# A change to a kernel

A Trainium2 kernel in raw Bass. Each change is traced through the code before it is run; then its result is given, and at the end why.

## The inputs

The reference program's inputs, by name, type and shape:

~~~text
L0_attn_x: float32 [2, 1024, 256]
L0_attn_norm_w: float32 [256]
L0_attn_norm_b: float32 [256]
L0_attn_x_proj_w: float32 [256, 256]
L0_attn_dt_proj_w: float32 [256, 128]
L0_attn_dt_proj_b: float32 [256]
L0_attn_A_log: float32 [256, 64]
L0_attn_D_param: float32 [256]
L0_attn_out_proj_w: float32 [256, 256]
L0_ffn_gate_w: float32 [64, 256]
L0_ffn_gate_bias: float32 [64]
L0_ffn_w_up_shared: float32 [256, 512]
L0_ffn_w_down_shared: float32 [512, 256]
L0_ffn_w1_experts: float32 [64, 256, 128]
L0_ffn_w2_experts: float32 [64, 128, 256]
~~~

## The kernel

This version passes the check below. Parts that the changes do not touch are left out, as marked.

~~~python
import math
import numpy as np
import concourse.bass as bass
from concourse import mybir
from contextlib import ExitStack
P = 128
T = 2048
NBATCH = 2
L = T // NBATCH
D = 256
N = 64
RANK = 128
PERIOD = 64
EXPERTS, TOPK, GROUPS, TOPG = 64, 6, 8, 4
# ... lines 15 to 18 left out
TT = T // P
BLK = 8
CH = D // BLK
PAIRS = CH // 2
SL = NBATCH * PAIRS
GRP = 8
# ... lines 25 to 29 left out
PACE, LAG = 2.3, 3
MBUF = 3
NPAIR = 80
# ... lines 33 to 39 stand in the diff
SUB = 4
NPK = 4
NGS = 4
# ... lines 43 to 45 left out
assert LATE <= (BLK - 1) * SL + GSLEAD - 1 and NMT >= (T * TOPK + EXPERTS * (P - 1)) // P
PARTS = 3
# ... lines 48 to 51 left out
def state_space_and_experts(nc, x, xprojT, dtT, vecs, A_l, outT, gateT, gbias, w_up, w_down, w_exp, out):
    f32, bf16 = mybir.dt.float32, mybir.dt.bfloat16
    i32, u32 = mybir.dt.int32, mybir.dt.uint32
    ALU, ACT, AX = mybir.AluOpType, mybir.ActivationFunctionType, mybir.AxisListType
    ctx = ExitStack()
    with ctx:
        def sb(name, shape, dt=f32):
            return ctx.enter_context(nc.sbuf_tensor(name, shape, dt))
        def sem(name):
            return ctx.enter_context(nc.semaphore(name))
# ... lines 62 to 68 left out
        X = sb("X", [P, TT, D])
        XN = sb("XN", [P, TT, D])
        xnT = sb("xnT", [P, 2, T])
        vec = sb("vec", [P, 2, 4])
        wn = sb("wn", [P, TT, TOPK])
# ... lines 74 to 76 left out
        Aneg = sb("Aneg", [P, P + PAIRS])
        Acur = sb("Acur", [P, NBATCH, PAIRS])
        B2 = sb("B2", [P, T])
        CB = sb("CB", [P, NBATCH, PERIOD, 32])
        H = sb("H", [P, 2 * GRP, L])
        U = sb("U", [P, 4, L])
        GS = sb("GS", [P, 2, L])
        PK = sb("PK", [P, NPK, 512], bf16)
        sel = sb("sel", [P, SUB, P], bf16)
# ... lines 86 to 90 left out
        XT = sb("XT", [P, 2, 2, P])
        RL = sb("RL", [P, 2, P])
        AS = sb("AS", [P, 2, P])
        YO = sb("YO", [P, MBUF, 2, D])
        ps = ctx.enter_context(nc.psum_tensor("ps", [P, 8, 512], f32))
        xn2T = H[:, 0:4, :].rearrange("p (h b) t -> p h (b t)", h=2)
        dpre = H[:, 4:6, :].rearrange("p b t -> p (b t)")
        Wproj = H[:, 6, 0:768].rearrange("p (k m) -> p k m", k=2)
        Wdt = H[:, 6, 768:1024]
# ... lines 100 to 113 stand in the diff
        hid = [WE[:, 2, 0, :], WE[:, 2, 1, :], XG[:, 0, :, :].rearrange("p u d -> p (u d)"),
               XG[:, 1, :, :].rearrange("p u d -> p (u d)")]
        scaled = [XT[:, u, k, :] for u in range(2) for k in range(2)] + [RL[:, 0, :], RL[:, 1, :], AS[:, 0, :], AS[:, 1, :]]\
            + [YO[:, 0, u, k * P:(k + 1) * P] for u in range(2) for k in range(2)]
        wo = sb("wo", [P, 2, D])
        dwo = sb("dwo", [P, 2, D])
        yA = XN[:, 0:8, :].rearrange("p a d -> p (a d)").rearrange("p (b t) -> p b t", b=NBATCH)
        yT = X[:, :, :].rearrange("p a d -> p (a d)").rearrange("p (h b t) -> p h b t", h=2, b=NBATCH)
        sc = U[:, 2, :]
        scb = U[:, 0, :]
        ra = U[:, 1, :]
        rb = H[:, 7, :]
        OH = [H[:, 8 + k // 2, k % 2 * 512:(k % 2 + 1) * 512].bitcast(bf16) for k in range(TOPK)]
        pos = H[:, 11, :]
# ... lines 128 to 134 stand in the diff
        bias_b = setup[:, 128:192]
        pid = setup[:, 192:194]
        parity = setup[:, 330:332]
        sel_by_half = AS[:, :, :].rearrange("p u t -> p (u t)").bitcast(bf16).rearrange("p (j m) -> p j m", j=SUB)
        ltri = setup[:, 200:264].bitcast(bf16)
        onesb = setup[:, 264:328].bitcast(bf16)
# ... lines 141 to 143 left out
        rstd = sb("rstd", [P, 2, TT])
# ... lines 145 to 147 left out
        w_in = sem("w_in")
        bias_in = sem("bias_in")
# ... lines 150 to 156 left out
        zeros_stored = sem("zeros_stored")
        zero_set = sem("zero_set")
        consts = sem("consts")
# ... lines 160 to 162 left out
        xn_ready = sem("xn_ready")
        job_done = sem("job_done")
# ... lines 165 to 167 left out
        act_evac = sem("act_evac")
        dve_evac = sem("dve_evac")
        proj_mm = sem("proj_mm")
        a_exp = sem("a_exp")
        z_ready = sem("z_ready")
        exp_ready = sem("exp_ready")
# ... lines 174 to 176 left out
        first_t = sem("first_part_of_dt")
        first_g = sem("first_part_of_g")
        rest_t = sem("rest_of_dt")
        rest_g = sem("rest_of_g")
        second_t = sem("second_part_of_dt")
        second_g = sem("second_part_of_g")
        split_t = sem("split_of_dt")
        split_g = sem("split_of_g")
        xn2_ready = sem("xn2_ready")
        oh_sc = sem("oh_sc")
        wn_summed = sem("wn_summed")
        pos_ready = sem("pos_ready")
        parts_stored = sem("parts_stored")
        oh_ready = sem("oh_ready")
# ... lines 191 to 194 left out
        slots_ready = sem("slots_ready")
# ... lines 196 to 226 left out
        s_pk = [sem(f"parts_loaded{n}") for n in range(NPK)]
        s_gs = [sem(f"g_rows_loaded{n}") for n in range(NGS)]
        g_stored = sem("g_stored")
# ... lines 230 to 232 left out
        sel_ready = sem("sel_ready")
        sel_turned = sem("sel_turned")
# ... lines 235 to 308 left out
        def rows_in(s):
            return [(n // TOPK, n % TOPK) for n in range(rows_until(s - 1), rows_until(s))]
        def sums(t):
            return ps[:, 6, 0:D]
# ... lines 313 to 331 stand in the diff
            return sum(1 for _, _, c in JOBS[:n + 1] if c == JOBS[n][2])
        @block.sync
        def _(sp):
            xv = x.rearrange("(k p) d -> p k d", p=P)
            for c in range(4):
                sp.dma_start(X[:, 4 * c:4 * c + 4, :], xv[:, 4 * c:4 * c + 4, :]).then_inc(s_x[c], 16)
            sp.dma_start(vec[:, :, :], vecs).then_inc(w_in, 16)
            sp.dma_start(Wgate, gateT).then_inc(w_in, 16)
            sp.dma_start(Wproj, xprojT).then_inc(w_in, 16)
            sp.dma_start(Wdt, dtT).then_inc(w_in, 16)
            sp.dma_start(Aneg[:, 0:P], A_l).then_inc(w_in, 16)
# ... lines 343 to 345 left out
            sp.dma_start(bias_b, gbias.partition_broadcast(P)).then_inc(bias_in, 16)
# ... lines 347 to 349 left out
            def store_zeros(first, last):
                for c in range(first, last):
                    sp.dma_start(zr[:, 8 * c:8 * c + 8, :], zeros).then_inc(zeros_stored, 16)
            pad = pk_d.rearrange("s (c g a) t -> (s c) g a t", g=4, a=4)
            for c in range(4):
# ... lines 355 to 361 stand in the diff
                sub = q // (PAIRS // SUB) * (D // (2 * SUB)) + q % (PAIRS // SUB)
                sp.dma_start(PK[:, q % NPK, :],
                             pk_d[bass.ds(block_no * (PAIRS // SUB) + sub, 1)].rearrange("s (c r) t -> (s r) c t", r=16))\
                    .then_inc(s_pk[q % NPK], 16)
            def load_g(block_no, c):
                b, pair = c // PAIRS % NBATCH, c % PAIRS
                two_rows = g_d[bass.ds(block_no * CH + 2 * pair, 2), b, :]
                sp.dma_start(gslot[dma_slot(c)], two_rows.unsqueeze(0).broadcast_to((N, 2, L)))\
                    .then_inc(s_gs[dma_slot(c)], 16)
            def store_parts(q, kind, split, first, second):
                h, b = q // 2, q % 2
                sp.wait_ge(first, q + 1)
                sp.wait_ge(second, q + 1)
                sp.wait_ge(split, q + 1)
                for a in range(PARTS):
                    src = prt[q % 2][:, kind, :] if a == 2 else prt3[q % 2][:, 2 * kind + a, :]
                    dst = pk_d.rearrange("s (c k f a) t -> (s c) k f a t", k=2, f=2, a=4)
                    c0 = b * D + h * P
                    sp.dma_start(dst[c0:c0 + P, kind, :, a], src.rearrange("p (f t) -> p f t", f=2))\
# ... lines 381 to 395 stand in the diff
            for c in range(2):
                sp.dma_start(map_d[c * P:(c + 1) * P, :],
                             mapv[:, c:c + 1]).then_inc(map_stored, 16)
# ... lines 399 to 404 stand in the diff
                store_parts(q, 1, split_g, first_g, second_g)
            sp.wait_ge(parts_stored, 16 * 24)
            sp.wait_ge(g_stored, 16 * 4)
# ... lines 408 to 418 left out
            def store_group(F, blk, s):
                par = s // GRP % 2
                sp.wait_ge(y_evac, F + 1)
                b, half = (s // PAIRS), (s // GRP) % 2
# ... lines 423 to 427 left out
            def body(it, moe):
                for s in range(SL):
                    if it == 0 and s == 20:
                        sp.wait_ge(sh_copied, TT)
                        sp.dma_start(xs_d.rearrange("(k p) d -> p k d", p=P), X[:, :, :]).then_inc(xs_stored, 16)
                    if again_piece(it, s) is not None:
# ... lines 434 to 436 left out
                        sp.dma_start(XN[:, k, :], xs_d[k * P:(k + 1) * P, :]).then_inc(x_again, 16)
                    if it == PRE and s == 2 * FIRST - 4:
                        sp.wait_ge(scattered, 16 * TT * TOPK)
# ... lines 440 to 446 left out
                    if s % SUB == 0:
                        q = s // SUB + NPK - 1
                        if not beyond(it, q * SUB):
                            sp.wait_ge(dt_bcast, it * SL + (q - NPK + 1) * SUB + 1)
# ... lines 451 to 500 left out
            for k in range(TT):
                sp.wait_ge(out_ready, k + 1)
                sp.dma_start(out[k * P:(k + 1) * P, :], XN[:, k, :]).then_inc(s_os[k % 2], 16)
# ... lines 504 to 510 left out
        def _(pool):
            nc.gpsimd.memset(CB[:, :, :, :], 0.0).then_inc(zero_set, 1)
            nc.gpsimd.memset(ident[:, :], 0.0).then_inc(pchain, 1)
            nc.gpsimd.memset(sel_by_half, 0.0).then_inc(pchain, 1)
            pool.wait_ge(pchain, 1)
            nc.gpsimd.affine_select(out=ident[:, :], in_=ident[:, :], compare_op=ALU.not_equal, fill=1.0,
                                    base=0, pattern=[[-1, P]], channel_multiplier=1).then_inc(consts, 1)
            nc.gpsimd.memset(tri, 1.0).then_inc(pchain, 1)
            nc.gpsimd.memset(ltri, 1.0).then_inc(pchain, 1)
            nc.gpsimd.memset(onesb, 1.0).then_inc(consts, 1)
# ... lines 521 to 525 left out
            nc.gpsimd.iota(iota_e, pattern=[[1, EXPERTS]], base=0, channel_multiplier=0,
                           allow_small_or_imprecise_dtypes=True).then_inc(consts, 1)
            nc.gpsimd.iota(pid, pattern=[[P, 2]], base=0, channel_multiplier=1,
                           allow_small_or_imprecise_dtypes=True).then_inc(consts, 1)
            pool.wait_ge(pchain, 4)
            tv = tri.rearrange("p (g h) -> p g h", g=GROUPS)
            nc.gpsimd.affine_select(out=tv, in_=tv, compare_op=ALU.is_gt, fill=0.0, base=0,
                                    pattern=[[1, GROUPS], [-1, GROUPS]], channel_multiplier=0)\
                .then_inc(consts, 1)
            nc.gpsimd.affine_select(out=ltri, in_=ltri, compare_op=ALU.is_gt, fill=0.0, base=0,
                                    pattern=[[1, P]], channel_multiplier=-1).then_inc(consts, 1)
            pool.wait_ge(consts, 6)
            for a in range(PARTS):
                for g in range(4):
                    pool.wait_ge(sel_ready, 4 * a + g)
                    v = sel_by_half[32 * g:32 * g + 32, :, :].rearrange("p j (h n) -> p j h n", h=2)
                    nc.gpsimd.affine_select(out=v, in_=v, compare_op=ALU.not_equal, fill=1.0, base=-2 * SUB * a,
                                            pattern=[[-2, SUB], [-1, 2], [0, N]], channel_multiplier=1)\
                        .then_inc(sel_ready, 1)
            pool.wait_ge(sel_ready, 4 * PARTS)
            def scatter(n):
                k, t = n // TT, n % TT
                if t == 0:
                    pool.wait_ge(slots_ready, k + 1)
                pool.indirect_dma_start(xg_d, bass.IndirectOffsetOnAxis(ap=slot[:, k, t:t + 1].bitcast(u32), axis=0),
                                        XN[:, t, :], None).then_inc(scattered, 16)
            def body(it):
                for s in range(SL):
                    c = s + GLEAD
                    if not beyond(it, c) and on_gpsimd(it, c):
# ... lines 556 to 562 left out
                        nc.gpsimd.tensor_tensor(U[:, c % 4, :], rows, B2[:, b * L:(b + 1) * L],
                                                ALU.mult).then_inc(u_pool, 1)
# ... lines 565 to 580 left out
            def gather(n):
                t, k = n // TOPK, n % TOPK
                if t >= 3:
                    pool.wait_ge(rows_summed, t - 2)
                pool.indirect_dma_start(row(n), None, yg_d,
# ... lines 586 to 595 stand in the diff
            for n in range(AHEAD):
                scatter(n)
            for it in range(PRE):
                body(it)
            for it in range(PRE, BLK - 1):
                body(it)
            body(BLK - 1)
            for n in range(gathers_until(BLK * SL - 1), TT * TOPK):
# ... lines 604 to 634 stand in the diff
                    act.wait_ge(parts_stored, 16 * 12)
                nc.scalar.copy(prt3[q % 2][:, 2 * kind, :], upper(l_t[q % 2] if kind else z_t[q]))\
# ... lines 637 to 667 stand in the diff
            def shared_steps(first, last):
                for s in range(first, last):
                    q, i = s // 8, s % 8
                    bank = ps[:, shared_bank(s), :]
                    if i < 4:
                        n = 4 * q + i
                        act.wait_ge(up_mm, n + 1)
                        nc.scalar.activation(bank, bank, ACT.Relu).then_inc(up_relu, 1)
                        act.wait_ge(up_relu, n + 1)
                        nc.scalar.activation(hid[i], bank, ACT.Square).then_inc(up_sq, 1)
                    else:
                        t = 4 * q + i - 4
                        act.wait_ge(sh_mm, t + 1)
                        nc.scalar.copy(X[:, t, :], bank[:, 0:D]).then_inc(sh_copied, 1)
            shared_steps(0, SH_FIRST)
            for q in range(4):
                n = JN["prefix", q]
# ... lines 685 to 699 stand in the diff
            second_part(2, 0)
            second_part(3, 0)
            shared_steps(23, SH_LAST)
            second_part(2, 1)
            second_part(3, 1)
            def decay(it, c):
# ... lines 706 to 709 left out
                nc.scalar.activation(a_tile(c), a_tile(c), ACT.Exp, scale=Acur[:, b, pair:pair + 1]).then_inc(a_ready, 1)
            def turn(h, b, first, last):
                yv = (yT[:, h, b, :] if h else yA[:, b, :]).rearrange("p (r c) -> p c r", r=PERIOD)[:, first:last, :]
                zv = xnT[:, h, b * L:(b + 1) * L].rearrange("p (c r) -> p c r", r=PERIOD)[:, first:last, :]
                nc.scalar.copy(zv, yv).then_inc(y_turned, 1)
            def scale_ident(m):
                t, k = m // TOPK, m % TOPK
                if m == 0:
                    act.wait_ge(consts, 1)
                    act.wait_ge(slots_ready, TOPK)
# ... lines 720 to 725 left out
            def keep_sum(t):
                act.wait_ge(rows_summed, t + 1)
                nc.scalar.copy(XN[:, t, :], sums(t)).then_inc(comb, 1)
            def evac_group(F, par):
# ... lines 730 to 733 left out
                nc.scalar.copy(YS[:, par, :], ps[:, 7, 0:P]).then_inc(y_evac, 1)
            def body(it, moe):
                for s in range(SL):
# ... lines 737 to 755 left out
                    if taken is not None:
                        act.wait_ge(moe_T, taken + 1)
                        nc.scalar.copy(XT[:, :, :, :].rearrange("p u k t -> p (u k t)"), ps[:, 6, :]).then_inc(moe_xT, 1)
                    for k, c in copies(it, s):
# ... lines 760 to 762 left out
                        nc.scalar.copy(GS[:, act_slot(c), 512 * k:512 * k + 512], ps[:, 5, :]).then_inc(g_copied, 1)
# ... lines 764 to 778 left out
            def outputs(p):
                act.wait_ge(moe_L2, p + 2)
                act.wait_ge(s_mo[p % MBUF], p // MBUF * 16 + 16)
                nc.scalar.copy(YO[:, p % MBUF, :, :].rearrange("p u d -> p (u d)"), ps[:, 6, :]).then_inc(moe_out, 1)
# ... lines 783 to 799 left out
        def _(dve):
            count = [0]
            def link(ins):
                count[0] += 1
                ins.then_inc(chain, 1)
                dve.wait_ge(chain, count[0])
            V = nc.vector
            for k in range(TT):
                if k % 4 == 0:
                    dve.wait_ge(s_x[k // 4], 16)
                ins = V.bn_stats(st6[:, k, :], X[:, k, :])
                if k == TT - 1:
                    link(ins)
            for k in range(TT):
                ins = V.bn_aggr(mv[:, k, :], st6[:, k, :])
# ... lines 815 to 817 left out
            link(V.tensor_tensor(nwt[:, 0, :], nwt[:, 0, :], mv[:, :, 1], ALU.mult))
            V.tensor_scalar(rtmp[:, 1, :], nwt[:, 0, :], EPS, None, ALU.add).then_inc(stats_ready, 1)
            dve.wait_ge(sqrt_ready, 1)
            link(V.reciprocal(rstd[:, :, :], rstd[:, :, :]))
            link(V.tensor_tensor(nwt[:, :, :], rstd[:, :, :], rstd[:, :, :], ALU.mult))
            link(V.tensor_tensor(nwt[:, :, :], nwt[:, :, :], rtmp[:, :, :], ALU.mult))
            link(V.tensor_scalar(nwt[:, :, :], nwt[:, :, :], -0.5, 1.5, ALU.mult, ALU.add))
            link(V.tensor_tensor(rstd[:, :, :], rstd[:, :, :], nwt[:, :, :], ALU.mult))
# ... lines 826 to 851 stand in the diff
                    if q >= 2:
                        dve.wait_ge(second_g, q - 1)
                    link(V.tensor_scalar(u_t[b], e_t[q], 1.0, None, ALU.add))
                    link(V.scalar_tensor_tensor(u_t[b], u_t[b], -1.0, e_t[q], ALU.add, ALU.subtract))
                for q in two:
                    b = q % 2
                    dve.wait_ge(ln_ready, q + 1)
                    link(V.tensor_tensor(l_t[b], l_t[b], u_t[b], ALU.subtract))
                    V.scalar_tensor_tensor(z_t[q], z_t[q], 0.0, l_t[b], ALU.max, ALU.add).then_inc(dt_done, 1)
                    dve.wait_ge(dt_done, q + 1)
                for q in two:
# ... lines 863 to 869 stand in the diff
                    V.tensor_tensor(u_t[b], l_t[b], upper(l_t[b]), ALU.subtract).then_inc(rest_g, 1)
                if h:
# ... lines 872 to 894 stand in the diff
            V.memset(Aneg[:, P:], 0.0).then_inc(aneg_ready, 1)
            bc8 = lambda a: a.unsqueeze(2).broadcast_to((P, P, 8))
            link(V.tensor_reduce(g1, t8(scb), AX.X, ALU.max))
            link(V.tensor_tensor(t8(ra), t8(scb), bc8(g1), ALU.is_equal))
            V.tensor_reduce(g2, t8(ra), AX.X, ALU.add)
            link(V.scalar_tensor_tensor(rb, ra, -BIG, scb, ALU.mult, ALU.add))
            V.tensor_reduce(g3, t8(rb), AX.X, ALU.max)
# ... lines 902 to 920 left out
            for t in range(TT):
                ins = V.max(top[:, t, :], t64(scb)[:, t, :])
            link(ins)
            for t in range(TT):
                ins = V.max_index(idx[:, t, :], top[:, t, :], t64(scb)[:, t, :])
# ... lines 926 to 939 stand in the diff
            link(V.tensor_scalar(wsum, wsum, 1e-20, None, ALU.add))
            link(V.reciprocal(wsum, wsum))
            link(V.tensor_scalar(wsum, wsum, SCALE, None, ALU.mult))
            link(V.tensor_tensor(wn[:, :, :], wn[:, :, :], wsum.unsqueeze(2).broadcast_to((P, TT, TOPK)), ALU.mult))
            dve.wait_ge(act_evac, evac_no(JN["prefix", 3]))
            run = t64(rb)
            link(V.tensor_copy(run[:, 0, :], t64(tot)[:, 0, :]))
# ... lines 947 to 961 left out
            V.tensor_tensor(t64(pos), t64(pos), nt.unsqueeze(1).broadcast_to((P, TT, EXPERTS)), ALU.add).then_inc(pos_ready, 1)
# ... lines 963 to 970 left out
            for k in range(TOPK):
                link(V.tensor_tensor(weighted[k % 2], OH[k], pos, ALU.mult))
                link(summed(k, weighted[k % 2]))
                V.tensor_copy(slot[:, k, :], rc[:, 256 + 16 * k:272 + 16 * k]).then_inc(slots_ready, 1)
            dve.wait_ge(zeros_stored, 16 * (NXT // 8 + 4))
            for d2 in range(2):
                link(V.tensor_reduce(parity[:, d2:d2 + 1], ident[:, d2:P:2], AX.X, ALU.add))
            for b in range(2):
                n = JN["C", b]
                dve.wait_ge(job_done, n + 1)
                cv = CB[:, b, :, :].rearrange("p (j i) m -> p j (i m)", j=4)
                cp = ps[:, job_bank(n), 0:PERIOD].rearrange("p (j i) -> p j i", j=4)
# ... lines 983 to 988 stand in the diff
                b = c // PAIRS % NBATCH
                if two_g(it, c):
                    dve.wait_ge(g_bcast, 2 * by_vector(it, c) + 2)
                    V.tensor_tensor(U[:, c % 4, :].rearrange("p (a c) -> p a c", a=2), ps[:, 4:6, :],
                                    B2[:, b * L:(b + 1) * L].rearrange("p (a c) -> p a c", a=2), ALU.mult)\
                        .then_inc(g_used, 2)
                else:
                    dve.wait_ge(g_bcast, 2 * by_vector(it, c) + k + 1)
                    V.tensor_tensor(U[:, c % 4, 512 * k:512 * k + 512], ps[:, 4, :],
# ... lines 998 to 1006 stand in the diff
                    dve.wait_ge(y_filled, at_least_0(it * 4 + s // GRP - 1))
                if on_gpsimd(it, s):
                    dve.wait_ge(u_pool, by_gpsimd(it, s) + 3)
# ... lines 1010 to 1012 left out
                V.tensor_tensor_scan(H[:, (s // GRP % 2) * GRP + s % GRP, :],
                                     a_tile(s), U[:, s % 4, :], 0.0, ALU.mult, ALU.add).then_inc(scan_done, 1)
            def body(it, moe):
                for s in range(SL):
                    scan(it, s)
                    if not beyond(it, s + 1) and half_g(it, s + 1):
                        product(it, s + 1, 1)
# ... lines 1020 to 1027 stand in the diff
                body(it, False)
            for it in range(PRE, BLK - 1):
                body(it, True)
# ... lines 1031 to 1037 left out
        def _(pe):
            mm = nc.tensor.matmul
            def shared_step(s):
# ... lines 1041 to 1053 left out
                if i < 4:
                    for k in range(2):
                        ins = nc.tensor.matmul(o, wup[:, k, i * P:(i + 1) * P], xnT[:, k, 512 * q:512 * q + 512],
                                               start=(k == 0), stop=(k == 1))
                    ins.then_inc(up_mm, 1)
                else:
# ... lines 1060 to 1067 left out
                    ins = nc.tensor.matmul(o[:, 0:D], ident[:, :], X[:, t, :], start=False, stop=True)
                    ins.then_inc(sh_mm, 1)
            for n, (kind, q, _) in enumerate(JOBS):
                if (kind, q) == ("prefix", 0):
                    pe.wait_ge(wsh_in, 32)
                    pe.wait_ge(act_evac, evac_no(JN["B", 3]))
                    for s in range(SH_FIRST):
# ... lines 1075 to 1084 stand in the diff
                    src = XN if kind == "xnT" else XN2
                    h, g4 = q % 2, q // 2
                    pe.wait_ge(xn_ready if kind == "xnT" else xn2_ready, 4 * g4 + 4)
                    for j in range(4):
# ... lines 1089 to 1096 stand in the diff
                            ins = mm(bank[:, j * 64:(j + 1) * 64], xnT[:, k, t * P:(t + 1) * P], Wgate[:, k, :],
                                     start=(k == 0), stop=(k == 1))
# ... lines 1099 to 1105 stand in the diff
                            ins = mm(bank[:, 0:PERIOD], Wproj[:, k, m0:m0 + P], xn2T[:, k, q * L:q * L + PERIOD],
                                     start=(k == 0), stop=(k == 1))
                        else:
                            ins = mm(bank, Wproj[:, k, m0:m0 + P], xn2T[:, k, 512 * q:512 * q + 512],
                                     start=(k == 0), stop=(k == 1))
                elif kind == "dt":
                    h, tq = q // 4, q % 4
                    pe.wait_ge(act_evac, evac_no(JN["dpre", tq]))
# ... lines 1114 to 1128 stand in the diff
                hb = H[:, (s // GRP % 2) * GRP:(s // GRP % 2) * GRP + GRP, :]\
                    .rearrange("p g (c r) -> p g c r", r=PERIOD)
                if first == 0:
                    pe.wait_ge(scan_done, (F + 1) * GRP)
                    pe.wait_ge(y_evac, F)
                for i in range(first, last):
                    for j in range(4):
                        o = ps[32 * j:32 * j + 32, 7, 0:P].rearrange("p (g c) -> p g c", g=GRP)
                        ins = mm(o, CB[:, b, 16 * j + i, :], hb[:, :, :, 16 * j + i], start=(i == 0), stop=(i == 15))
                if last == 16:
                    ins.then_inc(y_filled, 1)
            def parts_for(it, c):
                q = c // SUB
                pe.wait_ge(s_pk[q % NPK], (it * (SL // SUB // NPK) + q // NPK + 1) * 16)
# ... lines 1143 to 1171 left out
            def body(it, moe):
                for s in range(SL):
# ... lines 1174 to 1190 left out
                    if middle is not None:
# ... lines 1192 to 1195 left out
                        for u in range(2):
                            for k in range(2):
                                ins = mm(ps[:, 4, u * P:(u + 1) * P], W1[:, middle % MBUF, u, k, :], XT[:, u, k, :],
                                         start=(k == 0), stop=(k == 1))
                        ins.then_inc(moe_L1, 1)
                    if taken is not None:
                        pe.wait_ge(s_mx[taken % MBUF], taken // MBUF * 16 + 16)
                        pe.wait_ge(moe_out, pairs_until(n - 2) + 2)
                        for k in range(4):
                            ins = nc.tensor.transpose(ps[:, 6, k * P:(k + 1) * P],
                                                      XG[:, taken % MBUF, k // 2, k % 2 * P:(k % 2 + 1) * P], ident[:, :])
                        ins.then_inc(moe_T, 1)
# ... lines 1208 to 1235 left out
            def second_layer(p, copied):
                pe.wait_ge(moe_sq, p + 1)
                pe.wait_ge(moe_xT, copied)
                for u in range(2):
                    ins = mm(ps[:, 6, u * D:(u + 1) * D], AS[:, u, :], W2[:, p % MBUF, u, :], start=True, stop=True)
# ... lines 1241 to 1300 left out
~~~

## The check

Each version is built for the chip and then run in the instruction-level simulator with its race detector on. The run must end, and the outputs must be finite and agree with the reference within bounds. A version can fail by a data race, a semaphore race, a deadlock, NaN or inf, wrong values, a read of memory that it has not written, or a refusal by the build. The simulator fills memory that was never written with NaN and refuses most reads of bytes that still belong to an earlier tile. The race detector takes semaphore waits and drains, with what follows from them, as order. Queue order serves between TensorE's matmuls and transposes, except in the row-tile case below; on another engine it does not order a compute instruction's write after an earlier compute instruction's read, whatever the distance. It also counts as data races, when nothing orders them, two engines on one PSUM bank and 32-partition quadrant, reads included; two matmuls from different row tiles of one tiling mode into one bank and quadrant; and two Pool instructions in which different Q7 cores both read or both write the same 16 partitions, the cores being counted from each operand's start partition. A wait on an engine's compute instruction covers its earlier compute instructions. Most reads of SBUF or PSUM bytes last written under another tensor's name are refused, padding included.

## Change 1, to the kernel above

~~~diff
--- before.py
+++ after.py
@@ -33,7 +33,7 @@
 SLOTS = SL // 2 * (BLK - 1 - PRE)
 REST = 14
 FIRST = 2
-AHEAD, PER_SCAN = 32, 2.4
+AHEAD, PER_SCAN = 48, 2.4
 NMT = 2 * NPAIR
 NXT = NMT
 DLEAD, GLEAD, ULEAD = 2, 4, 3
@@ -100,14 +100,15 @@
         Wgate = U[:, 3, 0:128].rearrange("p (k m) -> p k m", k=2)
         XN2 = H[:, 8:12, :].rearrange("p a (b c) -> p (a b) c", c=D)
         flat = lambda a: a.rearrange("p a t -> p (a t)").bitcast(bf16).rearrange("p (a t) -> p a t", t=L)
-        z_t = [U[:, 0, :], H[:, 7, :], U[:, 3, :], H[:, 7, :]]
-        e_t = [U[:, 1, :], H[:, 14, :], U[:, 2, :], H[:, 14, :]]
         upper = lambda a: a.bitcast(bf16).rearrange("p (t two) -> p t two", two=2)[:, :, 1]
-        u_t = [H[:, 13, :], H[:, 15, :]]
+        yo_part = YO[:, 0:2, :, :].rearrange("p m u d -> p (m u d)")
+        z_t = [H[:, 15, :], yo_part, U[:, 3, :], H[:, 4, :]]
+        e_t = [GS[:, 0, :], GS[:, 1, :], U[:, 2, :], H[:, 5, :]]
+        r_t = [U[:, 0, :], U[:, 1, :], H[:, 15, :], yo_part]
+        u_t = [H[:, 13, :], H[:, 14, :]]
         l_t = [H[:, 8, :], H[:, 10, :]]
         prt3 = [flat(GS[:, :, :]), flat(H[:, 11:13, :])]
-        prt = [flat(H[:, 9:10, :]), YO[:, 0:2, :, :].rearrange("p m u d -> p (m u d)").bitcast(bf16)
-               .rearrange("p (a t) -> p a t", t=L)]
+        prt = [flat(H[:, 9:10, :]), flat(H[:, 7:8, :])]
         gslot = [X[:, 4 * n:4 * n + 4, :].rearrange("p a d -> p (a d)") for n in range(NGS)]
         wup = WE[:, 0, :, :]
         wdn = WE[:, 1, :, :].rearrange("p u (k m) -> p (u k) m", k=2)
@@ -128,7 +129,7 @@
         tot = H[:, 12, :]
         rc = H[:, 13, :]
         small = H[:, 14, 0:832]
-        weighted = [U[:, 1, :], U[:, 3, :], U[:, 2, :]]
+        weighted = [U[:, 1, :], U[:, 3, :], U[:, 0, :]]
         setup = XT[:, :, :, :].rearrange("p u k t -> p (u k t)")
         tri = setup[:, 0:64]
         iota_e = setup[:, 64:128]
@@ -313,19 +314,21 @@
         def rows_summed_in(s):
             return next((t for t, k in rows_in(s - 1) if k == TOPK - 1), None)
         block = ctx.enter_context(nc.Block())
-        JOBS = ([(kind, 2 * g + h, who) for g in range(4) for kind, who in (("xn2T", "dve"), ("xnT", "act")) for h in range(2)]
-                + [("dpre", q, "act") for q in range(3)] + [("dt", q, "dve") for q in range(2)]
-                + [("dpre", 3, "act")] + [("dt", q, "dve") for q in range(2, 4)]
-                + [("logit", q, "act") for q in range(2)] + [("B", q, "act") for q in range(4)]
+        JOBS = ([("xnT", q, "act") for q in range(6)] + [("logit", 0, "act")]
+                + [("xnT", q, "act") for q in range(6, 8)] + [("logit", 1, "act")]
+                + [("xn2T", q, "act") for q in range(8)] + [("dpre", q, "act") for q in range(4)]
+                + [("dt", q, "act") for q in range(4)] + [("B", q, "act") for q in range(4)]
                 + [("C", q, "dve") for q in range(2)]
-                + [("prefix", q, "act") for q in range(4)] + [("dt", q, "dve") for q in range(4, 8)])
+                + [("prefix", q, "act") for q in range(4)] + [("dt", q, "act") for q in range(4, 8)])
         JN = {(k, q): n for n, (k, q, _) in enumerate(JOBS)}
+        BANKS = ([0, 1, 2, 3, 4, 5, 6, 7, 0, 1] + [2, 3, 4, 5, 6, 7, 0, 1] + [2, 3, 4, 5] + [6, 7, 0, 1]
+                 + [2, 3, 4, 5] + [6, 7] + [0, 1, 2, 3] + [0, 1, 2, 3])
+        assert len(BANKS) == len(JOBS)
+        def job_bank(n):
+            return BANKS[n]
         def bank_user(n):
-            return n - 8 if n < 36 else n - 4
-        def job_bank(n):
-            return n % 8 if n < 36 else n - 36
-        assert JN["prefix", 0] == 32 and JN["dt", 4] == 36 and [job_bank(JN["B", q]) for q in (2, 3)] == [4, 5]
-        SH_FIRST, SH_LAST = 12, 24
+            return max((m for m in range(n) if BANKS[m] == BANKS[n]), default=None)
+        SH_FIRST, SH_LAST = 4, 24
         def shared_bank(step):
             return 4 + step % 2 if step < SH_LAST else 6
         def evac_no(n):
@@ -355,7 +358,7 @@
                 sp.dma_start(pad[c * P:(c + 1) * P, :, PARTS, :],
                              CB[:, :, :, :].rearrange("p b r m -> p (b r m)")[:, 0:1024].bitcast(bf16)
                              .rearrange("p (g t) -> p g t", g=4)).then_inc(zeros_stored, 16)
-            store_zeros(0, 7)
+            store_zeros(0, NXT // 8)
             def load_rates(block_no, b):
                 sp.dma_start(Acur[:, b, :], Aneg[:, bass.ds(block_no * PAIRS, PAIRS)]).then_inc(s_acur[b], 16)
             def load_sub(block_no, q):
@@ -381,15 +384,6 @@
                         .then_inc(parts_stored, 16)
                 if kind == 1:
                     sp.dma_start(g_d[h * P:(h + 1) * P, b, :], l_t[q % 2]).then_inc(g_stored, 16)
-            for q in range(2):
-                store_parts(q, 0, split_t, first_t, second_t)
-            for q in range(2):
-                store_parts(q, 1, split_g, first_g, second_g)
-            sp.wait_ge(parts_stored, 16 * 12)
-            sp.wait_ge(zeros_stored, 16 * 11)
-            for n in range(NPK - 1):
-                load_sub(0, n)
-            store_zeros(7, NXT // 8)
             sp.wait_ge(aneg_ready, 2)
             load_rates(0, 0)
             sp.wait_ge(map_ready, 1)
@@ -399,6 +393,14 @@
             sp.wait_ge(map_stored, 32)
             sp.dma_start(emap[:, :], map_d.rearrange("a b -> b a")).then_inc(map_loaded, 16)
             sp.wait_ge(map_loaded, 16)
+            for q in range(2):
+                store_parts(q, 0, split_t, first_t, second_t)
+            for q in range(2):
+                store_parts(q, 1, split_g, first_g, second_g)
+            sp.wait_ge(parts_stored, 16 * 12)
+            sp.wait_ge(zeros_stored, 16 * (NXT // 8 + 4))
+            for n in range(NPK - 1):
+                load_sub(0, n)
             for q in range(2, 4):
                 store_parts(q, 0, split_t, first_t, second_t)
             for q in range(2, 4):
@@ -586,10 +588,10 @@
                                         bass.IndirectOffsetOnAxis(ap=slot[:, k, t:t + 1].bitcast(u32), axis=0))\
                     .then_inc(s_g[n % RING], 16)
             def weight(k):
-                pool.wait_ge(oh_ready, TOPK)
-                if k >= 2:
-                    pool.wait_ge(wn_summed, k - 1)
-                nc.gpsimd.tensor_tensor(weighted[k % 2], OH[k], sc, ALU.mult).then_inc(oh_sc, 1)
+                pool.wait_ge(oh_ready, k + 1)
+                if k >= 3:
+                    pool.wait_ge(wn_summed, k - 2)
+                nc.gpsimd.tensor_tensor(weighted[k % 3], OH[k], sc, ALU.mult).then_inc(oh_sc, 1)
             for k in range(TOPK):
                 weight(k)
             pool.wait_ge(zeros_stored, 16 * (NXT // 8 + 4))
@@ -604,31 +606,69 @@
                 gather(n)
         @block.scalar
         def _(act):
-            act.wait_ge(sel_ready, 4 * PARTS)
-            nc.scalar.copy(sel[:, :, :].rearrange("p j (n h) -> p j h n", h=2),
-                           sel_by_half.rearrange("p j (h n) -> p j h n", h=2)).then_inc(sel_turned, 1)
             act.wait_ge(stats_ready, 1)
             nc.scalar.activation(rstd[:, :, :], rtmp[:, :, :], ACT.Sqrt).then_inc(sqrt_ready, 1)
-            for t in range(TT):
-                act.wait_ge(xn_ready, t + 1)
-                nc.scalar.activation(XN2[:, t, :], XN[:, t, :], ACT.Copy, scale=rstd[:, 1, t:t + 1]).then_inc(xn2_ready, 1)
-            for q in range(8):
+            def turned_xn(q):
                 act.wait_ge(job_done, JN["xnT", q] + 1)
                 h, g4 = q % 2, q // 2
                 nc.scalar.copy(xnT[:, h, 512 * g4:512 * g4 + 512], ps[:, job_bank(JN["xnT", q]), :])\
                     .then_inc(act_evac, 1)
+            def turned_xn2(q):
+                act.wait_ge(job_done, JN["xn2T", q] + 1)
+                act.wait_ge(w_in, 80)
+                h, g4 = q % 2, q // 2
+                nc.scalar.activation(xn2T[:, h, 512 * g4:512 * g4 + 512], ps[:, job_bank(JN["xn2T", q]), :], ACT.Identity,
+                                     bias=vec[:, h, 1:2], scale=vec[:, h, 0:1]).then_inc(act_evac, 1)
+            def exp_of_logits(q):
+                n = JN["logit", q]
+                act.wait_ge(job_done, n + 1)
+                nc.scalar.activation(U[:, 2, q * 512:(q + 1) * 512], ps[:, job_bank(n), :], ACT.Exp, scale=-1.0)\
+                    .then_inc(act_evac, 1)
+            def normed_again(g4):
+                for t in range(4 * g4, 4 * g4 + 4):
+                    act.wait_ge(xn_ready, t + 1)
+                    nc.scalar.activation(XN2[:, t, :], XN[:, t, :], ACT.Copy, scale=rstd[:, 1, t:t + 1])\
+                        .then_inc(xn2_ready, 1)
+            for q in range(6):
+                turned_xn(q)
+            exp_of_logits(0)
+            for q in range(6, 8):
+                turned_xn(q)
+            exp_of_logits(1)
+            act.wait_ge(w_in, 80)
+            nc.scalar.activation(Aneg[:, 0:P], Aneg[:, 0:P], ACT.Exp).then_inc(a_exp, 1)
+            normed_again(0)
+            for g4 in range(1, 4):
+                normed_again(g4)
+                turned_xn2(2 * g4 - 2)
+                turned_xn2(2 * g4 - 1)
+            turned_xn2(6)
+            turned_xn2(7)
             for q in range(4):
                 n = JN["dpre", q]
                 act.wait_ge(job_done, n + 1)
                 nc.scalar.copy(dpre[:, 512 * q:512 * q + 512], ps[:, job_bank(n), :]).then_inc(act_evac, 1)
+            def dt_before_softplus(q):
+                h = q // 2
+                if q >= 2:
+                    act.wait_ge(slots_ready, TOPK)
+                for c in range(2):
+                    n = JN["dt", 2 * q + c]
+                    act.wait_ge(job_done, n + 1)
+                    nc.scalar.activation(z_t[q][:, 512 * c:512 * c + 512], ps[:, job_bank(n), :], ACT.Identity,
+                                         bias=vec[:, h, 2:3]).then_inc(act_evac, 1)
+            def size_of(q):
+                act.wait_ge(act_evac, evac_no(JN["dt", 2 * q + 1]))
+                nc.scalar.activation(e_t[q], z_t[q], ACT.Abs).then_inc(z_ready, 1)
             def log_of_one_plus(q):
                 act.wait_ge(exp_ready, q + 1)
+                act.wait_ge(slots_ready, TOPK)
                 if q >= 2:
                     act.wait_ge(g_stored, 16 * 2)
                 nc.scalar.activation(l_t[q % 2], e_t[q], ACT.Ln, bias=1.0).then_inc(ln_ready, 1)
             def exp_of(q):
                 act.wait_ge(z_ready, q + 1)
-                nc.scalar.activation(e_t[q], e_t[q], ACT.Exp).then_inc(exp_ready, 1)
+                nc.scalar.activation(e_t[q], e_t[q], ACT.Exp, scale=-1.0).then_inc(exp_ready, 1)
             def first_part(q, kind):
                 act.wait_ge(g_done if kind else dt_done, q + 1)
                 if q >= 2:
@@ -637,31 +677,21 @@
                     .then_inc(first_g if kind else first_t, 1)
             def second_part(q, kind):
                 act.wait_ge(rest_g if kind else rest_t, q + 1)
-                nc.scalar.copy(prt3[q % 2][:, 2 * kind + 1, :], upper(u_t[q % 2] if kind else e_t[q]))\
+                nc.scalar.copy(prt3[q % 2][:, 2 * kind + 1, :], upper(u_t[q % 2] if kind else r_t[q]))\
                     .then_inc(second_g if kind else second_t, 1)
-            exp_of(0)
-            exp_of(1)
-            log_of_one_plus(0)
-            log_of_one_plus(1)
-            first_part(0, 0)
-            first_part(1, 0)
-            first_part(0, 1)
-            first_part(1, 1)
             for q in range(2):
-                n = JN["logit", q]
-                act.wait_ge(job_done, n + 1)
-                nc.scalar.activation(U[:, 2, q * 512:(q + 1) * 512], ps[:, job_bank(n), :], ACT.Exp, scale=-1.0)\
-                    .then_inc(act_evac, 1)
-            second_part(0, 0)
-            second_part(1, 0)
-            second_part(0, 1)
-            second_part(1, 1)
-            act.wait_ge(w_in, 80)
-            nc.scalar.activation(Aneg[:, 0:P], Aneg[:, 0:P], ACT.Exp).then_inc(a_exp, 1)
+                dt_before_softplus(q)
+            for q in range(2):
+                size_of(q)
+            for q in range(2):
+                exp_of(q)
             for q in range(4):
                 n = JN["B", q]
                 act.wait_ge(job_done, n + 1)
                 nc.scalar.copy(B2[:, 512 * q:512 * q + 512], ps[:, job_bank(n), :]).then_inc(act_evac, 1)
+            act.wait_ge(sel_ready, 4 * PARTS)
+            nc.scalar.copy(sel[:, :, :].rearrange("p j (n h) -> p j h n", h=2),
+                           sel_by_half.rearrange("p j (h n) -> p j h n", h=2)).then_inc(sel_turned, 1)
             act.wait_ge(wend_in, 16)
             for h in range(2):
                 nc.scalar.activation(dwo[:, h, :], wo[:, h, :], ACT.Copy, scale=vec[:, h, 3:4]).then_inc(dwo_ready, 1)
@@ -685,15 +715,30 @@
                 act.wait_ge(job_done, n + 1)
                 dst = pos if q < 2 else tot
                 nc.scalar.copy(dst[:, 512 * (q % 2):512 * (q % 2) + 512], ps[:, job_bank(n), :]).then_inc(act_evac, 1)
-            shared_steps(SH_FIRST, 20)
-            exp_of(2)
-            exp_of(3)
-            shared_steps(20, 21)
+            shared_steps(SH_FIRST, 16)
+            log_of_one_plus(0)
+            log_of_one_plus(1)
+            for q in range(2, 4):
+                dt_before_softplus(q)
+            for q in range(2, 4):
+                size_of(q)
+            first_part(0, 0)
+            first_part(1, 0)
+            for q in range(2, 4):
+                exp_of(q)
+            first_part(0, 1)
+            first_part(1, 1)
+            second_part(0, 0)
+            second_part(1, 0)
+            second_part(0, 1)
+            second_part(1, 1)
+            shared_steps(16, 20)
             log_of_one_plus(2)
             log_of_one_plus(3)
-            shared_steps(21, 22)
+            shared_steps(20, 21)
             first_part(2, 0)
             first_part(3, 0)
+            shared_steps(21, 22)
             first_part(2, 1)
             first_part(3, 1)
             shared_steps(22, 23)
@@ -826,26 +871,8 @@
             for k in range(TT):
                 V.tensor_scalar(XN[:, k, :], X[:, k, :], mv[:, k, 0:1], rstd[:, 0, k:k + 1],
                                 ALU.subtract, ALU.mult).then_inc(xn_ready, 1)
-            dve.wait_ge(w_in, 80)
-            for q in range(8):
-                n = JN["xn2T", q]
-                dve.wait_ge(job_done, n + 1)
-                h, g4 = q % 2, q // 2
-                V.tensor_scalar(xn2T[:, h, 512 * g4:512 * g4 + 512], ps[:, job_bank(n), :], vec[:, h, 0:1], vec[:, h, 1:2],
-                                ALU.mult, ALU.add).then_inc(dve_evac, 1)
             def steps_of_two(h):
                 two = (2 * h, 2 * h + 1)
-                for q in two:
-                    if q >= 2:
-                        dve.wait_ge(first_t, q - 1)
-                        dve.wait_ge(second_t, q - 1)
-                    for c in range(2):
-                        n = JN["dt", 2 * q + c]
-                        dve.wait_ge(job_done, n + 1)
-                        V.tensor_scalar(z_t[q][:, 512 * c:512 * c + 512], ps[:, job_bank(n), :], vec[:, h, 2:3], None, ALU.add)\
-                            .then_inc(dve_evac, 1)
-                    dve.wait_ge(dve_evac, evac_no(n))
-                    V.scalar_tensor_tensor(e_t[q], z_t[q], -1.0, z_t[q], ALU.mult, ALU.min).then_inc(z_ready, 1)
                 for q in two:
                     b = q % 2
                     dve.wait_ge(exp_ready, q + 1)
@@ -863,7 +890,9 @@
                     b = q % 2
                     V.tensor_tensor(l_t[b], z_t[q], xn2T[:, h, b * L:(b + 1) * L], ALU.mult).then_inc(g_done, 1)
                 for q in two:
-                    V.tensor_tensor(e_t[q], z_t[q], upper(z_t[q]), ALU.subtract).then_inc(rest_t, 1)
+                    if q >= 2:
+                        dve.wait_ge(first_t, q - 1)
+                    V.tensor_tensor(r_t[q], z_t[q], upper(z_t[q]), ALU.subtract).then_inc(rest_t, 1)
                 dve.wait_ge(g_done, 2 * h + 2)
                 for q in two:
                     b = q % 2
@@ -872,23 +901,21 @@
                     dve.wait_ge(parts_stored, 16 * 12)
                 dve.wait_ge(rest_t, 2 * h + 2)
                 for q in two:
-                    V.tensor_tensor(prt[q % 2][:, 0, :], e_t[q], upper(e_t[q]), ALU.subtract).then_inc(split_t, 1)
+                    V.tensor_tensor(prt[q % 2][:, 0, :], r_t[q], upper(r_t[q]), ALU.subtract).then_inc(split_t, 1)
                 dve.wait_ge(rest_g, 2 * h + 2)
                 for q in two:
                     b = q % 2
                     V.tensor_tensor(prt[b][:, 1, :], u_t[b], upper(u_t[b]), ALU.subtract).then_inc(split_g, 1)
-            steps_of_two(0)
-            dve.wait_ge(act_evac, evac_no(JN["logit", 1]))
-            dve.wait_ge(bias_in, 16)
-            dve.wait_ge(consts, 6)
-            dve.wait_ge(split_g, 2)
             t8 = lambda a: a.rearrange("p (g e) -> p g e", e=8)
             t64 = lambda a: a.rearrange("p (t e) -> p t e", e=EXPERTS)
             g1, g2, g3, gs, pen = (small[:, 128 * n:128 * n + 128] for n in range(5))
-            link(V.tensor_scalar(sc, sc, 1.0, None, ALU.add))
-            link(V.reciprocal(sc, sc))
-            dve.wait_ge(first_t, 2)
-            dve.wait_ge(second_t, 2)
+            for q in range(2):
+                half = sc[:, 512 * q:512 * q + 512]
+                dve.wait_ge(act_evac, evac_no(JN["logit", q]))
+                link(V.tensor_scalar(half, half, 1.0, None, ALU.add))
+                link(V.reciprocal(half, half))
+            dve.wait_ge(bias_in, 16)
+            dve.wait_ge(consts, 6)
             link(V.tensor_tensor(t64(scb), t64(sc), bias_b.unsqueeze(1).broadcast_to((P, TT, EXPERTS)), ALU.add))
             dve.wait_ge(a_exp, 1)
             V.tensor_scalar(Aneg[:, 0:P], Aneg[:, 0:P], -1.0, None, ALU.mult).then_inc(aneg_ready, 1)
@@ -926,14 +953,13 @@
             link(ins)
             link(V.tensor_copy(idf, idx))
             iob = iota_e.unsqueeze(1).broadcast_to((P, TT, EXPERTS))
-            dve.wait_ge(parts_stored, 16 * 12)
-            dve.wait_ge(g_stored, 16 * 2)
+            dve.wait_ge(job_done, JN["xn2T", 7] + 1)
             for k in range(TOPK):
                 V.tensor_tensor(t64(OH[k]), iob, idf[:, :, k:k + 1].broadcast_to((P, TT, EXPERTS)),
                                 ALU.is_equal).then_inc(oh_ready, 1)
             for k in range(TOPK):
                 dve.wait_ge(oh_sc, k + 1)
-                V.tensor_reduce(wn[:, :, k], t64(weighted[k % 2]), AX.X, ALU.add).then_inc(wn_summed, 1)
+                V.tensor_reduce(wn[:, :, k], t64(weighted[k % 3]), AX.X, ALU.add).then_inc(wn_summed, 1)
             dve.wait_ge(wn_summed, TOPK)
             wsum = small[:, 640:656]
             link(V.tensor_reduce(wsum, wn[:, :, :], AX.X, ALU.add))
@@ -983,6 +1009,7 @@
                 V.tensor_scalar(cv[:, :, 0:511:34], cp, parity[:, 0:1], None, ALU.mult)
                 V.tensor_scalar(cv[:, :, 1:512:34], cp, parity[:, 1:2], None, ALU.mult).then_inc(dve_evac, 1)
             dve.wait_ge(slots_ready, TOPK)
+            steps_of_two(0)
             steps_of_two(1)
             dve.wait_ge(split_g, 4)
             def product(it, c, k):
@@ -998,9 +1025,9 @@
                                     B2[:, b * L + 512 * k:b * L + 512 * k + 512], ALU.mult).then_inc(g_used, 1)
             def scan(it, s):
                 i = it * SL + s
+                if i == 4:
+                    dve.wait_ge(first_t, 4)
                 if i == GRP - 1:
-                    dve.wait_ge(first_t, 4)
-                if isinstance(it, int) and i == GRP:
                     dve.wait_ge(parts_stored, 16 * 24)
                     dve.wait_ge(g_stored, 16 * 4)
                 if s % GRP == 0:
@@ -1020,8 +1047,6 @@
                     if not beyond(it, s + ULEAD) and not on_gpsimd(it, s + ULEAD):
                         product(it, s + ULEAD, 0)
             for c in range(ULEAD):
-                if c == 2:
-                    dve.wait_ge(second_t, 3)
                 product(0, c, 0)
             dve.wait_ge(first_t, 3)
             for it in range(PRE):
@@ -1075,10 +1100,8 @@
                         shared_step(s)
                 bank = ps[:, job_bank(n), :]
                 last = bank_user(n)
-                if n >= 8 and JOBS[last][2] == "act":
+                if last is not None:
                     pe.wait_ge(act_evac, evac_no(last))
-                elif n >= 8:
-                    pe.wait_ge(dve_evac, evac_no(last))
                 if kind in ("xnT", "xn2T"):
                     if n == 0:
                         pe.wait_ge(consts, 1)
@@ -1089,8 +1112,7 @@
                         ins = nc.tensor.transpose(bank[:, j * P:(j + 1) * P], src[:, 4 * g4 + j, h * P:(h + 1) * P],
                                                   ident[:, :])
                 elif kind == "logit":
-                    if q == 0:
-                        pe.wait_ge(act_evac, 8)
+                    pe.wait_ge(act_evac, evac_no(JN["xnT", 4 * q + 3]))
                     for j in range(8):
                         t = 8 * q + j
                         for k in range(2):
@@ -1099,7 +1121,7 @@
                 elif kind in ("B", "C", "dpre"):
                     if (kind, q) == ("dpre", 0):
                         pe.wait_ge(w_in, 80)
-                    pe.wait_ge(dve_evac, 2 * q + 2 if kind == "dpre" else 8)
+                    pe.wait_ge(act_evac, evac_no(JN["xn2T", 2 * q + 1 if kind == "dpre" else 7]))
                     m0 = {"dpre": 0, "B": P, "C": 2 * P}[kind]
                     for k in range(2):
                         if kind == "C":
@@ -1114,15 +1136,21 @@
                     ins = mm(bank, Wdt[:, h * P:(h + 1) * P], dpre[:, 512 * tq:512 * tq + 512], start=True, stop=True)
                 else:
                     if q == 0:
-                        pe.wait_ge(oh_ready, TOPK)
                         pe.wait_ge(consts, 6)
-                    for k in range(TOPK):
-                        ins = mm(bank, ltri if q < 2 else onesb, OH[k][:, 512 * (q % 2):512 * (q % 2) + 512],
-                                 start=(k == 0), stop=(k == TOPK - 1))
+                    for k in range(TOPK if q == 3 else 0):
+                        pe.wait_ge(oh_ready, k + 1)
+                        for p in range(4):
+                            ins = mm(ps[:, job_bank(JN["prefix", p]), :], ltri if p < 2 else onesb,
+                                     OH[k][:, 512 * (p % 2):512 * (p % 2) + 512], start=(k == 0), stop=(k == TOPK - 1))
+                            if k == TOPK - 1 and p < 3:
+                                ins.then_inc(job_done, 1)
+                    if q < 3:
+                        continue
                 ins.then_inc(job_done, 1)
             for s in range(SH_FIRST, SH_LAST):
                 shared_step(s)
-            pe.wait_ge(dve_evac, evac_no(JN["dt", 7]))
+            pe.wait_ge(act_evac, evac_no(JN["dt", 7]))
+            pe.wait_ge(dve_evac, evac_no(JN["C", 1]))
             pe.wait_ge(sh_copied, SH_LAST // 2)
             def y_rows(F, s, first, last):
                 b = s // PAIRS
~~~

### Trace

1. The hunks, in order.
 - AHEAD goes from 32 to 48 scatters.
 - Aliases move: z_t = H15, YO, U3, H4; e_t = GS0, GS1, U2, H5; new r_t = U0, U1, H15, YO; u_t = H13, H14; prt[1] = H7; weighted[2] = U0.
 - JOBS is reordered, with logits placed before xn2T and dpre; BANKS is new; SH_FIRST is 4.
 - SP stores all zeros first, and the part stores move behind the map traffic.
 - Pool's `weight` rotates over three buffers and waits on oh_ready per k.
 - ACT takes over the xn2T and dt evacuations and the absolute value, and runs the logit exponentials earlier; sel_turned moves later.
 - DVE loses the xn2T and dt evacuations and two waits on w_in and parts_stored; steps_of_two(0) runs after slots_ready.
 - The scan guards change to i == 4 and i == 7.
 - PE changes its bank waits, the logit wait, and the prefix loop.

2. Job table. JOBS has 6+1+2+1+8+4+4+4+2+4+4 = 40 entries, and BANKS has 10+8+4+4+4+2+4+4 = 40. Job 8 (xnT 7) takes bank 0, whose last user is job 0. dt 4 to dt 7 take banks 0 to 3 from prefix 0 to 3. C takes banks 6 and 7, last used by dt 0 and dt 1, both evacuated by ACT. No job follows C in its banks, so `if last is not None: pe.wait_ge(act_evac, ...)` never picks a DVE job. ACT evacuates in the order xnT 0-5, logit 0, xnT 6-7, logit 1, xn2T, dpre, dt 0-3, B, prefix, dt 4-7, which equals its order in JOBS. The counts match.

3. Prefix loop. For q = 0, 1, 2 the range is 0 and `continue` runs, so only bank waits are issued. At q = 3, each k runs four matmuls, and at k = 5 the first three increment job_done, with the trailing `ins.then_inc(job_done, 1)` giving the fourth. The values stay one per job in job order. Four groups lie in four different banks, so no start flag clears another group's bits. Closed.

4. Shared steps use banks 4 and 5, which B 2 and B 3 held. `pe.wait_ge(act_evac, evac_no(JN["B", 3]))` precedes them. Banks 6 and 7 are protected later by `pe.wait_ge(dve_evac, evac_no(JN["C", 1]))`, where the count is 2.

5. Does z_t[3] = H4 or e_t[3] = H5 overwrite dpre (H4:6) too early? z_t[3] is written after dt 6 and dt 7 are done, while H4 is read by dt 4 and dt 5; TensorE matmuls complete in order. H5 is read by dt 6 and dt 7, and size_of(3) waits for the evacuation of dt 7. Closed.

6. GS holds e_t[0], e_t[1] and prt3[0]. first_part(0, 0) overwrites GS0 after dt_done 1, which follows ln_ready and the linked reads of e_t[0]. first_part(0, 1) overwrites GS1 after g_done 1, which follows both dt_done waits. Closed.

7. r_t[2] = H15 held z_t[0]. ACT's read is covered by `dve.wait_ge(first_t, q - 1)`, and DVE's own reads by the rest_t and g_done waits of the first pair. r_t[3] = YO follows with first_t 2. r_t[0] and r_t[1] in U0 and U1 are read by second_part(0, 0) and (1, 0). The second pair waits second_g 1 and 2, and those ACT instructions come after them, so product(0, 0) is ordered.

8. Scan slots: s = 4 writes H4 after first_t 4. s = 7 writes H7 (prt[1]) after parts_stored 16*24 and g_stored 16*4, and s = 8 onward inherits that. OH writes over XN2 wait for job_done of xn2T 7. sc in U2 is overwritten by size_of(2) only after slots_ready, hence after every oh_sc. Which small tiles the left-out alias lines place is not printed, so nothing is claimed about them.

9. Now the removed waits and the new order of PE. Wgate is `U[:, 3, 0:128]`. Its writer is `sp.dma_start(Wgate, gateT).then_inc(w_in, 16)`, the second of the five weight loads that count w_in to 80. Its readers are the logit matmuls, `mm(bank[:, j * 64:(j + 1) * 64], xnT[...], Wgate[:, k, :], ...)`. Does PE wait on w_in before them?
 - The only wait printed on PE is `if (kind, q) == ("dpre", 0): pe.wait_ge(w_in, 80)`.
 - Before the change, dpre 0 came ahead of logit 0, so that wait covered Wgate.
 - After it, logit 0 is job 6 and logit 1 is job 9, while dpre 0 is job 18.

10. Is w_in reached through another engine? Logit 0 now waits `act_evac, evac_no(JN["xnT", 3])` = 4.
 - ACT up to there waits only stats_ready and job_done for xnT 0 to 3. Its first `act.wait_ge(w_in, 80)` stands after exp_of_logits(1), which itself needs logit 1.
 - PE's xnT jobs wait on consts 1 and xn_ready. consts 1 comes from Pool after pchain 1.
 - xn_ready comes from DVE, which waits on s_x[0] to s_x[3] and sqrt_ready. `dve.wait_ge(w_in, 80)` used to stand after the XN loop, and is removed; it never stood ahead of xn_ready in the printed lines. Lines 815 to 817 are left out and sit inside the statistics, which use no weights in the neighbouring lines.

11. Does queue order help? X and Wgate are both issued from SP, X first. By the Trainium skill's DMA page, nothing orders DMAs across the 16 engines and only the full completion count shows that data has landed. s_x belongs to X loads issued earlier, so it says nothing of a later Wgate load in any case. The bank wait of job 6 is None, as bank 6 is fresh.

12. So the DMA write of U3[0:128] and the PE read in logit 0 have no semaphore path between them. In time the load may well have landed, as the statistics over 16 tiles take longer, so the numbers may be right. The race detector goes by waits, not by time, so it still reports the pair. Logit 1 (job 9) has the same gap.

13. Remaining places. xn2T's ACT evacuation waits w_in 80 for vec. dt's bias is covered by that earlier wait on the same engine. B and C come after dpre 0. AHEAD = 48 stays in the k-major scatter, with slots_ready waited at t = 0 of each k. The SP move raises a cycle question: the map traffic needs DVE's router, which needs no stored parts any more, since that wait was dropped. ACT's second part of the first pair precedes any need for parts_stored 12. No cycle appears.

14. Weighing: the bank and alias moves close, the most delicate being r_t[2] over z_t[0]. The lost w_in coverage of Wgate occurs on every schedule and very early. It would be reported as an unordered DMA write and matmul read on U, unless a left-out line carries a wait. The forecast is a data race.

Verdict before the run: it fails with a data race (chance of passing: 6 in 100).

### Result

The version failed with a data race.

~~~text
RaceCondition: Single-core race (core 0)
READ(U) without proper synchronization with prior op WRITE(U) that updates w_in to 32, but this READ only waited on w_in >= 0. The prior op is SDMA packets on HWDGE queue of SP (qSPDynamicHW) engines 0,1,2,3,4,5,6,7,8,9,10,11,12,13,14,15 (#5 on engine 0).
Prior Instruction I-57 :  SP DMACopy out=[dt.float32@U_set+3072:[[4096, 128], [1, 128]]] in=[dt.float32@gateT_dram_set:[[128, 128], [1, 128]]] queue=qSPDynamicHW mode=Copy oob_is_err=True cce_op=AluOpType.bypass single_packet=False ant_dge_precooked=True  update:S[w_in]+=16
Current Instruction I-8369 :  PE Matmult wait:S[act_evac]>=4 out=[dt.float32@ps_set+3072:[[4096, 128], [1, 64]]] in=[dt.float32@U_set+3072:[[4096, 128], [1, 64]], dt.float32@xnT_set:[[4096, 128], [1, 128]]] start_tensor_calc=True stop_tensor_calc=False tile_size=(128, 128) tile_position=(0, 0) 
~~~

## Trying a fix

Step 9 found this: the `gateT` load into U at 3072 brings `w_in` to 32, and logit 0, writing bank 6 at 3072, waits only on `act_evac` 4. PE must wait for all 80, since loads sharing `w_in` may finish out of order.

~~~diff
--- before.py
+++ after.py
@@ -1113,4 +1113,6 @@
                                                   ident[:, :])
                 elif kind == "logit":
+                    if q == 0:
+                        pe.wait_ge(w_in, 80)
                     pe.wait_ge(act_evac, evac_no(JN["xnT", 4 * q + 3]))
                     for j in range(8):
~~~

The five loads counted by `w_in` total 80 and stand on SP before any printed wait on PE's work, so the new wait covers `Wgate` for both logits and should close no cycle. Printed readers of the other weights already follow a full wait. The remaining risk is a second fault hidden by this early stop, above all in the moved aliases of U, H, GS and `YO` or in their left-out users. Chance of passing: 72 in 100.

The patched version failed with a data race.

~~~text
RaceCondition: Single-core race (core 0)
WRITE(H) without proper synchronization with prior op READ(H) which is DVE instruction #204, but this WRITE is only synchronized with DVE instructions through #201.
Prior Instruction I-7135 : DVE TensorTensor wait:S[rest_of_g]>=2 out=[dt.bfloat16@H_set+19456:[[32768, 128], [1, 1024]]] in=[dt.float32@H_set+13312:[[16384, 128], [1, 1024]], dt.bfloat16@H_set+26625:[[32768, 128], [2, 1024]]] op=AluOpType.subtract  update:S[split_of_g]++1
Current Instruction I-7139 : DVE TensorScalarPtr wait:S[second_part_of_g]>=1 out=[dt.float32@H_set+13312:[[16384, 128], [1, 1024]]] in=[dt.float32@U_set+2048:[[4096, 128], [1, 1024]], 1] op0=AluOpType.add reverse0=False op1=AluOpType.bypass reverse1=False apply_transpose=False is_tensor_scalar_addr=False is_scalar_tensor_tensor=False is_tensor_tensor_scan=False negate_second_output=False  update:S[chain]++1
~~~

### A second try, on top of the first

The first fault is gone: `Wgate` is no longer reported, and another fault that it hid now shows. Offset 13312 is 13 * 1024, so both instructions use H[:, 13], which is `u_t[0]`. DVE #204 is the `split_g` subtraction for q = 0, reading it; I-7139 is the first `u_t[b]` write of q = 2. Its wait on `second_g` 1 follows `rest_g` 1 through ACT, and the ordering reaches only #201. Change 1 made the two pairs adjacent and took from the second its bank evacuations with their waits, leaving the DVE read unordered. The repair must wait for that read: `split_g` q - 1. The value is 1 for `u_t[0]` and 2 for `u_t[1]`, where q = 3 has the same slip over H[:, 14]. Waiting beside `second_g` covers both; waiting on `rest_g` would not.

~~~diff
--- before.py
+++ after.py
@@ -879,4 +879,5 @@
                     if q >= 2:
                         dve.wait_ge(second_g, q - 1)
+                        dve.wait_ge(split_g, q - 1)
                     link(V.tensor_scalar(u_t[b], e_t[q], 1.0, None, ALU.add))
                     link(V.scalar_tensor_tensor(u_t[b], u_t[b], -1.0, e_t[q], ALU.add, ALU.subtract))
~~~

Both `split_g` increments of the first pair precede the new waits on DVE, so no cycle can form, and each wait covers the earlier read of its `u_t`. The writes to `r_t[2]` and `r_t[3]` already follow the `rest_t`, `g_done` and `first_t` waits, and the scans follow `split_g` 4. What remains is a further hidden race in the moved aliases, above all against the left-out Pool and scan waits or users of `YO`. Chance of passing: 77 in 100.

The patched version passed the check.

The pass confirms both waits together, in the simulator only, as the patched version was not run on a chip. They cure both faults and keep the reordering; logit 0 now waits for all five loads. In the last cause, "`q = 3` has the same slip" is false: linked DVE instructions after `split_g` already order the `H[:, 14]` write, so `split_g` 2 adds nothing. The reach to #201 comes from DVE's own `rest_g` 2 wait.

## Why change 1 failed

For the first fault, the message says that the read of U waited on no count of `w_in` at all. By the Trainium skill's DMA page, only the full completion count shows that the data has landed. Before the change, dpre 0's wait for 80 stood ahead of logit 0 and covered `Wgate`.

The second fault follows the check's rule that queue order on DVE does not order a write after an earlier read. Before the change, `dve.wait_ge(split_g, 2)` stood between the two pairs and covered the first pair's reads of `u_t`. The linked DVE instructions between the pairs and the second pair's `dve_evac` waits covered them too, and the change left none of these before the write of `u_t[0]`.

On a chip nothing orders the load of `Wgate` before logit 0 either, so a late load would give wrong logits. The statistics probably leave the load time to land; not run.

The trace in hindsight. The forecast of a data race was right, and steps 9 to 12 decided it. Step 10 named left-out lines 815 to 817 and only inferred that they hold no such wait; the result settles that they supply no cover.

Step 3 is false in "only bank waits are issued": at `q = 0` PE also waits on `wsh_in` and on `consts` 6 and runs the first shared steps, though nothing turned on it. Beside the lost `w_in` coverage, step 14 weighs only the bank and alias moves, and so misses `u_t[0]`, which stayed in `H[:, 13]` while the order of the work around it changed. Step 1 is short: it gives DVE's lost waits as two, on `w_in` and `parts_stored`, but the diff removes others too, `dve.wait_ge(split_g, 2)` among them. The reuse of `u_t` by the second pair was never tested. The first try's run showed that race on `u_t[0]`, once the first fault was gone, and the patched version closes it.

To carry over. When a job list is reordered, list for each job the DMA-loaded operands it reads and find the full-count wait now ahead of it, since a wait tied to another job may have covered it. For each wait, a link's wait included, that no longer stands between two uses of a buffer, look for later overwrites it protected, same-engine ones included.
